# A change to a kernel

A Trainium2 kernel in Tile. Each change is traced through the code before it is run; then its result is given, and at the end why.

## The inputs

From the reference program:

~~~python
kernel_name = 'mk_cond_resid_d2_seqx_r4_6b83bc'
~~~

The reference program's inputs, by name, type and shape:

~~~text
x: float32 [16, 256, 256]
cond_8: float32 [16, 8]
L0_cond_W_up: float32 [8, 512, 256]
L0_cond_b_up: float32 [8, 512]
L0_cond_W_gate: float32 [8, 512, 256]
L0_cond_b_gate: float32 [8, 512]
L0_cond_W_down: float32 [8, 256, 512]
L0_cond_b_down: float32 [8, 256]
L1_cond_skill_gate: float32 [8, 256, 1024]
L1_cond_skill_up: float32 [8, 256, 1024]
L1_cond_skill_down: float32 [8, 1024, 256]
L1_cond_shared_gate: float32 [256, 1024]
L1_cond_shared_up: float32 [256, 1024]
L1_cond_shared_down: float32 [1024, 256]
~~~

## The kernel

This version passes the check below.

~~~python
from contextlib import ExitStack
from functools import partial
import concourse.bass as bass
import concourse.tile as tile
from concourse import mybir
from concourse._compat import with_exitstack
F32 = mybir.dt.float32
I32 = mybir.dt.int32
AF = mybir.ActivationFunctionType
ALU = mybir.AluOpType
AX = mybir.AxisListType
FLT_MAX = 3.4028234663852886e38
B, S, D, E = 16, 256, 256, 8
H0, H1 = 512, 1024
P = 128
KD = D // P
KPS = (H0 // P // 2, H1 // P // 2)
NPR = B // 2
NA = 2 * B
NP1 = (B - 1 - E + 1) // 2
NP2 = (NA - E) // 2
NS1, NS2 = B - 1 - 2 * NP1, NA - 2 * NP2
NF = 5
NB = 3
N2 = 2 * S
QW = 2 * 4 * P
QB = QW + 4
SCALE = 1.0 / 12
SPINS = 5
STEPS = (
    ("X", "A11", "B11"),
    ("Y", "A12", "B21"),
    ("X", "S2", "T2"),
    ("Q", "S1", "nT1"),
    ("X", "nS3", "nT3"),
    ("Y", "A22", "nT4"),
    ("Q", "nS4", "B22"),
)
OPENS = (True, True, False, True, False, True, False)
A_AT = {"A11": 0, "A12": 1, "A21": 2, "A22": 3}
S_AT = {"S1": 0, "S2": 1, "nS3": 2, "nS4": 3}
C11, C21, C12, C22 = range(4)
B_AT = {"B11": 0, "B21": 1, "T2": 2, "B22": 3, "nT1": 4, "nT3": 5, "nT4": 6}
UP, SINGLE_UP = 2, 8
@with_exitstack
def kernel_body(
    ctx: ExitStack,
    tc: tile.TileContext,
    x: bass.AP,
    cond: bass.AP,
    wq0: bass.AP,
    wd0: bass.AP,
    wq1: bass.AP,
    wd1: bass.AP,
    out: bass.AP,
):
    nc = tc.nc
    SP, POOL = mybir.EngineType.SP, mybir.EngineType.Pool
    ENGINES = [SP, POOL, *(getattr(mybir.EngineType, e) for e in ("PE", "DVE", "Activation"))]
    ctx.enter_context(tc.manual_schedule())
    const = ctx.enter_context(tc.tile_pool(name="const", bufs=1))
    dram = ctx.enter_context(tc.tile_pool(name="dram", bufs=1, space=bass.MemoryType.DRAM))
    ps = ctx.enter_context(tc.tile_pool(name="ps", bufs=1, space=bass.MemoryType.PSUM))
    x1d = dram.tile([B, P, KD, S], F32, name="x1d")
    RINGS = {
        "q": (6, QB), "s": (5, QB), "d": (2, 4 * KPS[1] * P), "ds": (2, 4 * KPS[1] * P),
        "c": (2, 8 * S), "bt": (7, 7 * S), "xt": (2, 7 * S), "xs": (2, KD * S), "cp": (6, N2),
        "as": (0, N2), "dz": (5, S), "ys": (3, 4 * S), "z": (1, 4 * S), "bq": (6, 4),
    }
    BANKS = {"X": 2, "Y": 2, "Q": 2, "A": 1, "B": 1}
    rings = {
        tag: [const.tile([P, width], F32, name=f"{tag}{i}") for i in range(n)]
        for tag, (n, width) in RINGS.items()
    }
    rings |= {
        tag: [ps.tile([P, N2], F32, name=f"{tag}{i}") for i in range(n)] for tag, n in BANKS.items()
    }
    turns = {tag: list(range(len(ring))) for tag, ring in rings.items()}
    spare = const.tile([P, 4 * KPS[1] * P], F32, name="spare")
    for i, (tag, at) in enumerate((("xs", 2), ("xs", 3), ("as", 0), ("as", 1))):
        rings[tag].insert(at, spare[:, i * N2 : (i + 1) * N2])
        turns[tag].append(at)
    rings["d"].append(spare)
    HELD = ("s", "d", "bt", "ys", "cp", "dz")
    turns |= {("later", tag): [] for tag in HELD}
    def take(tag, *shape, of=None):
        i = turns[tag].pop(0)
        if tag not in HELD:
            turns[tag].append(i)
        else:
            assert (tag, of) not in turns
            turns[tag, of] = i
        t = rings[tag][i]
        n = 1
        for d in shape:
            n *= d
        t = t[:, :n]
        if len(shape) == 1:
            return t
        names = "abcd"[: len(shape)]
        return t.rearrange(
            f"p ({' '.join(names)}) -> p {' '.join(names)}", **dict(zip(names, shape))
        )
    def when_free(tag, f):
        if turns[tag] and not turns["later", tag]:
            f()
        else:
            turns["later", tag].append(f)
    def give(tag, of):
        turns[tag].append(turns.pop((tag, of)))
        if turns["later", tag]:
            turns["later", tag].pop(0)()
    def bank(tag):
        return take(tag, N2)
    lg0 = const.tile([1, 1, E], F32, name="lg0")
    nc.sync.dma_start(lg0.rearrange("p b e -> p (b e)"), cond[:, :E])
    lg = const.tile([P, B, E], F32, name="lg")
    first_x = take("xs", KD, S)
    nc.sync.dma_start(first_x, x[0])
    nc.sync.dma_start(lg.rearrange("p b e -> p (b e)"), cond.partition_broadcast(P))
    idle = take("cp", N2, of="idle")
    nc.vector.memset(idle, 1.0)
    spin = bank("Y")
    for _ in range(SPINS):
        nc.tensor.matmul(spin, lhsT=idle[:, :P], rhs=idle, start=True, stop=True)
    give("cp", "idle")
    em8 = const.tile([P, E], F32, name="em8")
    for e in range(E):
        nc.vector.memset(em8[:, e : e + 1], float(e - E))
    em8b = em8.unsqueeze(1).to_broadcast([P, B, E])
    num = const.tile([P, NA], F32, name="num")
    for i in range(NA):
        nc.gpsimd.memset(num[:, i : i + 1], float(i))
    def over_experts(t):
        return t.unsqueeze(2).to_broadcast([P, B, E])
    ats = const.tile([P, NA], F32, name="ats")
    made = {}
    steps = [[]]
    class Recorder:
        def __getattr__(self, name):
            return lambda *args: steps[-1].append(partial(getattr(nc.vector, name), *args))
        @staticmethod
        def step():
            steps.append([])
    def step(v):
        if v is not nc.vector:
            v.step()
    def as_index(v, dst, src, shift, most):
        v.tensor_scalar(dst, src, float(shift), float(most), ALU.add, ALU.min)
    def first_largest(v, t, k, at):
        n, b = t.shape[0], t.shape[1]
        m = const.tile([n, b], F32, name=f"m_{k}")
        v.tensor_reduce(m, t, AX.X, ALU.max)
        cand = const.tile([n, b, E], F32, name=f"cand_{k}")
        v.tensor_tensor(cand, t, m.unsqueeze(2).to_broadcast([n, b, E]), ALU.is_equal)
        v.tensor_tensor(
            cand, cand, em8[:n].unsqueeze(1).to_broadcast([n, b, E]), ALU.mult
        )
        v.tensor_reduce(at, cand, AX.X, ALU.min)
        return m
    sq = [take(tag, KD, 2, S, of="sq") for tag in ("z", "ys")]
    def square(i, n):
        return sq[i].rearrange("p c t s -> p (c t s)")[:, : n * n].rearrange("p (i j) -> p i j", i=n)
    def order_of_work(v, n, at, layer):
        tt, red = v.tensor_tensor, v.tensor_reduce
        a, b = square(0, n), square(1, n)
        numn = num[:, :n]
        def rows(t):
            return t.unsqueeze(2).to_broadcast([P, n, n])
        def cols(t):
            return t.unsqueeze(1).to_broadcast([P, n, n])
        def small(name, dt=F32):
            return const.tile([P, n], dt, name=f"{name}_{layer}")
        count, rank, odd, key, pos = map(small, ("count", "rank", "odd", "key", "pos"))
        ri = small("ri", I32)
        tt(b, rows(numn), cols(numn), ALU.is_gt)
        step(v)
        tt(a, rows(at), cols(at), ALU.is_equal)
        step(v)
        red(count, a, AX.X, ALU.add)
        step(v)
        tt(a, a, b, ALU.mult)
        step(v)
        red(rank, a, AX.X, ALU.add)
        step(v)
        v.tensor_copy(ri, rank)
        v.tensor_single_scalar(ri, ri, 1, ALU.bitwise_and)
        v.tensor_copy(odd, ri)
        tt(count, count, rank, ALU.subtract)
        tt(count, count, odd, ALU.add)
        v.tensor_scalar(count, count, 1.0, 4096.0, ALU.is_equal, ALU.mult)
        v.scalar_tensor_tensor(key, at, float(n), numn, ALU.mult, ALU.add)
        tt(key, key, count, ALU.add)
        tt(a, rows(key), cols(key), ALU.is_gt)
        step(v)
        red(pos, a, AX.X, ALU.add)
        step(v)
        tt(a, rows(numn), cols(pos), ALU.is_equal)
        step(v)
        def sorted_(dst, x):
            tt(b, a, x, ALU.mult)
            step(v)
            red(dst, b, AX.X, ALU.add)
            step(v)
        t = small("t")
        sorted_(t, cols(at))
        as_index(v, exs[layer], t, E, E - 1)
        made[layer, "e"] = len(steps)
        i = num[:, :B].unsqueeze(1).unsqueeze(1).to_broadcast([P, n, n // B, B])
        a4, b4 = (q.rearrange("p s (k b) -> p s k b", b=B) for q in (a, b))
        tt(b4, a4, i, ALU.mult)
        step(v)
        red(t, b, AX.X, ALU.add)
        step(v)
        as_index(v, bs[layer], t, 0, B - 1)
        made[layer, "b"] = len(steps)
        red(more, count, AX.X, ALU.add)
        step(v)
        v.tensor_scalar(more, more, -1.0 / (2 * 4096), E / 2, ALU.mult, ALU.add)
        v.tensor_scalar(more_i[layer], more, 0.0, float(MOST[layer]), ALU.max, ALU.min)
        if layer:
            sorted_(wsort, cols(wts.rearrange("p k b -> p (k b)")))
            v.tensor_scalar(nwsort, wsort, -1.0, None, ALU.mult)
    exs = [const.tile([P, n], I32, name=f"exs_{i}") for i, n in enumerate((B, NA))]
    bs = [const.tile([P, n], I32, name=f"bs_{i}") for i, n in enumerate((B, NA))]
    wsort = const.tile([P, NA], F32, name="wsort")
    nwsort = const.tile([P, NA], F32, name="nwsort")
    wts = const.tile([P, 2, B], F32, name="wts")
    more = const.tile([P, 1], F32, name="more")
    MOST = ((NS1 - 1) // 2, NS2 // 2)
    more_i = [const.tile([P, 1], I32, name=f"more_{i}") for i in range(2)]
    at1, at2 = ats[:, :B], ats[:, B:]
    def choices(v):
        tt, red = v.tensor_tensor, v.tensor_reduce
        hot = [const.tile([P, B, E], F32, name=f"hot_{k}") for k in range(2)]
        tt(hot[0], em8b, over_experts(at1), ALU.is_equal)
        step(v)
        lg2 = const.tile([P, B, E], F32, name="lg2")
        v.tensor_scalar(lg2, hot[0], -2.0, 1.0, ALU.mult, ALU.add)
        step(v)
        v.scalar_tensor_tensor(lg2, lg2, FLT_MAX, lg, ALU.mult, ALU.min)
        step(v)
        first_largest(v, lg2, 2, at2)
        step(v)
        tt(hot[1], em8b, over_experts(at2), ALU.is_equal)
        step(v)
        v.tensor_scalar(ats, ats, float(-E), -1.0, ALU.max, ALU.min)
        tot = const.tile([P, B], F32, name="tot")
        red(tot, rw, AX.X, ALU.add)
        step(v)
        v.reciprocal(tot, tot)
        tt(rw, rw, over_experts(tot), ALU.mult)
        step(v)
        for k in range(2):
            tt(hot[k], rw, hot[k], ALU.mult)
            step(v)
            red(wts[:, k, :], hot[k], AX.X, ALU.add)
            step(v)
        den = const.tile([P, B], F32, name="den")
        tt(den, wts[:, 0, :], wts[:, 1, :], ALU.add)
        v.reciprocal(den, den)
        step(v)
        wsc = const.tile([P, 2, B], F32, name="wsc")
        for k in range(2):
            tt(wts[:, k, :], wts[:, k, :], den, ALU.mult)
        v.tensor_scalar(wsc, wts, SCALE, None, ALU.mult)
        v.scalar_tensor_tensor(wts, wts, 1.0 - SCALE, wsc, ALU.mult, ALU.add)
        step(v)
        order_of_work(v, NA, ats, 1)
    at0 = const.tile([1, 1], F32, name="at0")
    idx0 = const.tile([1, 1], I32, name="idx0")
    first_largest(nc.vector, lg0, 0, at0)
    as_index(nc.vector, idx0, at0, E, E - 1)
    def held(t, i, most, engine=SP):
        return nc.values_load(
            t[0:1, i : i + 1],
            engines=[engine],
            min_val=0,
            max_val=most,
            skip_runtime_bounds_check_because="held between 0 and the largest index when it is made",
        )
    class Unit:
        def __init__(self, n, layer, at, batches_at=None):
            self.n, self.layer, self.at, self.batches_at = n, layer, at, batches_at
            self.kp = KPS[layer]
            self.q, self.s = {}, {}
            self.d_from = "s" if layer == 0 and self.width == 1 else "d"
            self.acts = []
        def expert(self):
            if self.at is None:
                return E
            if not hasattr(self, "e"):
                assert not self.layer or line.routed >= made[1, "e"]
                self.e = held(exs[self.layer], self.at, E - 1)
            return self.e
        def batch(self, t, engine=SP):
            if self.batches_at is None:
                assert not self.layer or line.routed >= made[1, "b"]
                return held(bs[self.layer], self.at + t, B - 1, engine)
            at = self.batches_at[t]
            return 0 if at == B - 1 else held(bs[0], at, B - 1, engine)
        def row(self, a, t, engine=SP):
            return a[bass.ds(self.batch(t, engine), 1)].rearrange("b p c s -> (b p) c s")
        def weight(self, t, sign=1):
            v = wsort if sign > 0 else nwsort
            return v[:, self.at + t : self.at + t + 1]
        def load_q(self, j, parts=1, behind=False):
            t = take("q", QB)
            if behind:
                nc.vector.memset(t[:1, 0:1], 0.0)
                nc.gpsimd.memset(t[:1, 1:2], 0.0)
                nc.scalar.activation(t[:1, 2:3], num[:1, :1], AF.Copy)
            w = (wq0, wq1)[self.layer]
            src = w[bass.ds(self.expert(), 1), j].rearrange("e p f -> (e p) f")
            width = src.shape[1]
            cuts = [0, QW // 2, width] if parts == 2 else [0, width]
            for lo, hi in zip(cuts, cuts[1:]):
                nc.sync.dma_start(t[:, lo:hi], src[:, lo:hi])
            self.q[j] = t[:, :QW].rearrange("p (m k h) -> p m k h", m=2, k=4)
            self.bq = getattr(self, "bq", {}) | {j: t[:, QW:]}
        def load_d(self):
            blocks = 4 * self.kp * P
            t = take(self.d_from, QB if self.d_from == "s" else 4 * KPS[1] * P, of=self)
            w = (wd0, wd1)[self.layer]
            src = w[bass.ds(self.expert(), 1)].rearrange("e p f -> (e p) f")
            nc.sync.dma_start(t[:, : src.shape[1]], src)
            self.d = t[:, :blocks].rearrange("p (k j h) -> p k j h", k=4, j=self.kp)
            if not self.layer:
                self.bd = t[:, blocks : blocks + KD]
        def load_x(self):
            src = (x, x1d)[self.layer]
            if self.width == 1:
                t = take("xs", KD, S)
            elif self.layer:
                t = take("xt", 7, S)
            else:
                t = take("bt", 7, S, of=self)
            for i in range(self.width):
                nc.sync.dma_start(t[:, 2 * i : 2 * i + 2, :], self.row(src, i))
            self.xt = t
        def done(self, ys):
            line.results.append((self.layer, lambda: self.send(ys)))
            if self is shared[-2]:
                line.send()
        def send(self, ys):
            for t in range(self.width):
                b = self.batch(t, POOL if self.layer else SP)
                def row(a):
                    return a[bass.ds(b, 1)].rearrange("b p c s -> (b p) c s")
                if self.layer:
                    nc.gpsimd.dma_start(row(out), ys[:, :, t, :], accum_op=ALU.add)
                else:
                    nc.sync.dma_start(row(x1d), ys[:, :, t, :])
                    nc.sync.dma_start(row(out), ys[:, :, t, :])
            if self.layer or self.width == 2:
                give("ys", self)
    class Pair(Unit):
        width, last = 2, False
        first, step = 18, None
        def sums_x(self):
            self.x = {n: self.xt[:, i, :] for n, i in B_AT.items()}
            if not self.layer:
                self.x["T2"] = take("dz", S, of=(self, "T2"))
            self.sums_b(self.xt, self.x["T2"])
        @staticmethod
        def sums_b(t, t2):
            tt = nc.vector.tensor_tensor
            tt(t[:, 4:6, :], t[:, 0:3:2, :], t[:, 2:4, :], ALU.subtract)
            tt(t2, t[:, C22, :], t[:, 4, :], ALU.add)
            tt(t[:, 6, :], t[:, C21, :], t2, ALU.subtract)
        @staticmethod
        def sums_a(a, s):
            tt = nc.gpsimd.tensor_tensor
            tt(s("S1"), a("A21"), a("A22"), ALU.add)
            tt(s("S2"), s("S1"), a("A11"), ALU.subtract)
            tt(s("nS3"), a("A21"), a("A11"), ALU.subtract)
            tt(s("nS4"), s("S2"), a("A12"), ALU.subtract)
        def sums_q(self, j):
            s = take("s", QB, of=(self, j))
            s = s[:, :QW].rearrange("p (m k h) -> p m k h", m=2, k=4)
            q = self.q[j]
            self.sums_a(lambda n: q[:, :, A_AT[n], :], lambda n: s[:, :, S_AT[n], :])
            self.s[j] = s
            if not self.layer:
                b = take("bq", 4)
                nc.gpsimd.tensor_copy(b, self.bq[j])
                self.bq[j] = b
        def sums_d(self):
            s = take("ds", 4, KPS[1], P)
            s = s[:, :, : self.kp]
            d = self.d
            self.sums_a(lambda n: d[:, A_AT[n]], lambda n: s[:, S_AT[n]])
            self.ds = s
        def load_z(self):
            self.z = take("z", KD, 2, S)
            self.stores = [], []
            self.out = [self.row(out, t, e) for t, e in enumerate((SP, mybir.EngineType.Activation))]
            for t in range(2):
                nc.sync.dma_start(self.z[:, :, t, :], self.row(out, t))
        def start(self):
            self.banks, self.copies, self.c = {}, {}, {}
        def copy(self, j, n):
            t = take("cp", N2, of=(self, n, j))
            nc.scalar.activation(t, self.banks["X", j], AF.Copy)
            self.copies[n, j] = t
        def combine(self, j, block, n, tag, op):
            nc.vector.tensor_tensor(
                self.c[j][:, block].rearrange("p m s -> p (m s)"),
                self.copies[n, j], self.banks[tag, j], op,
            )
            if block != C22:
                give("cp", (self, n, j))
        def up(self, j, k):
            tag, a, b = STEPS[k]
            if k == 0:
                self.c[j] = take("c", 4, 2, S)
            if OPENS[k]:
                self.banks[tag, j] = bank(tag)
            for m in range(2):
                nc.tensor.matmul(
                    self.banks[tag, j][:, bass.ts(m, S)],
                    lhsT=self.q[j][:, m, A_AT[a], :] if a in A_AT else self.s[j][:, m, S_AT[a], :],
                    rhs=self.x[b],
                    start=OPENS[k] and m == 0,
                    stop=True,
                    skip_group_check=True,
                )
            if k == 0:
                self.copy(j, "u1")
            elif k == 1:
                self.combine(j, C11, "u1", "Y", ALU.add)
            elif k == 2:
                if not self.layer and j == self.kp - 1:
                    give("dz", (self, "T2"))
                self.copy(j, "u2")
            elif k == 4:
                self.copy(j, "u3")
                self.combine(j, C22, "u3", "Q", ALU.subtract)
            elif k == 5:
                self.combine(j, C21, "u3", "Y", ALU.add)
            elif k == 6:
                self.combine(j, C12, "u2", "Q", ALU.subtract)
                give("s", (self, j))
        def act(self, j):
            t = take("bt", 7, S, of=(self, j))
            u, v = self.c[j][:, :, 0, :], self.c[j][:, :, 1, :]
            if self.layer:
                nc.scalar.activation(u, u, AF.Gelu_apprx_tanh)
                nc.vector.tensor_tensor(t[:, 0:4, :], u, v, ALU.mult)
            else:
                b = self.bq[j]
                for half in range(2):
                    k = slice(half, 4, 2)
                    bu, bg = b[:, half : half + 1], b[:, 2 + half : 3 + half]
                    nc.scalar.activation(u[:, k], u[:, k], AF.Silu, bias=bu)
                    nc.vector.scalar_tensor_tensor(t[:, k], v[:, k], bg, u[:, k], ALU.add, ALU.mult)
            self.acts.append(t)
        def act_sums(self, j):
            t = self.acts[j]
            self.sums_b(t, t[:, 2, :])
        def down(self, k):
            tag, a, b = STEPS[k]
            if k == 0:
                self.ys = take("ys", KD, 2, S, of=self)
            if OPENS[k]:
                self.banks[tag] = bank({"X": "A", "Q": "B", "Y": "Y"}[tag])
            src = self.d[:, A_AT[a]] if a in A_AT else self.ds[:, S_AT[a]]
            d = self.banks[tag][:, :S]
            for j in range(self.kp):
                nc.tensor.matmul(
                    d,
                    lhsT=src[:, j, :],
                    rhs=self.acts[j][:, B_AT[b], :],
                    start=OPENS[k] and j == 0,
                    stop=j == self.kp - 1,
                    skip_group_check=True,
                )
            def early(block):
                c, t = block % 2, block // 2
                e = take("dz", S, of=(self, block))
                self.copies[block] = e
                src = self.banks["X"][:, :S]
                if self.last:
                    nc.vector.tensor_tensor(e, self.z[:, c, t, :], src, ALU.add)
                elif not self.layer:
                    nc.vector.scalar_tensor_tensor(
                        e, src, self.bd[:, c : c + 1], self.xt[:, block, :], ALU.add, ALU.add
                    )
                else:
                    w = 1.0 if self.at is None else self.weight(t)
                    nc.scalar.activation(e, src, AF.Copy, scale=w)
            def late(block, tag, sign):
                c, t = block % 2, block // 2
                e, src = self.copies[block], self.banks[tag][:, :S]
                dst = self.ys[:, c, t, :]
                if self.layer and self.at is not None:
                    nc.vector.scalar_tensor_tensor(
                        dst, src, self.weight(t, sign), e, ALU.mult, ALU.add
                    )
                else:
                    nc.vector.tensor_tensor(dst, e, src, ALU.add if sign > 0 else ALU.subtract)
                if self.last:
                    queue = (nc.sync, nc.scalar)[t]
                    store = queue.dma_start(self.out[t][:, c, :], dst)
                    for other in self.stores[1 - t]:
                        tc.declare_no_dep(store.ins, other.ins, reason="another batch")
                    self.stores[t].append(store)
                give("dz", (self, block))
            if k == 0:
                early(C11)
            elif k == 1:
                late(C11, "Y", 1)
            elif k == 2:
                early(C12)
            elif k == 4:
                early(C22)
                early(C21)
                late(C22, "Q", -1)
            elif k == 5:
                late(C21, "Y", 1)
            elif k == 6:
                late(C12, "Q", -1)
                give("d", self)
                for j in range(self.kp):
                    give("bt", (self, j))
                if not self.layer:
                    give("bt", self)
                if not self.last:
                    self.done(self.ys)
        def run(self, line, among):
            self.start()
            for j in range(self.kp):
                line.quarter(self, j)
                for k in range(6):
                    line.main(UP, lambda j=j, k=k: self.up(j, k))
                line.later(2 * UP, lambda j=j: self.up(j, 6))
                line.later(
                    3 * UP, lambda j=j: when_free("bt", lambda: self.act(j))
                )
                line.later(6 * UP, lambda j=j: self.act_sums(j))
                for f in among[j] if j < len(among) else ():
                    f()
            step = self.step or (6 if self.layer else 3)
            for k in range(7):
                line.later(self.first + step * k, lambda k=k: self.down(k))
    class Single(Unit):
        width, po_bank = 1, "Y"
        def up(self, j):
            other = "Q" if self.layer or j % 2 == 0 else "Y"
            pu = [bank("X"), bank(other)]
            for m, dst in enumerate(pu):
                for half in range(2):
                    for c in range(KD):
                        nc.tensor.matmul(
                            dst[:, bass.ts(half, S)],
                            lhsT=self.q[j][:, m, 2 * half + c, :],
                            rhs=self.xt[:, c, :],
                            start=(c == 0),
                            stop=(c == KD - 1),
                        )
            gel = take("cp", N2, of=(self, "gel"))
            if self.layer:
                act = take("cp", N2, of=(self, j))
                nc.scalar.activation(gel, pu[0], AF.Gelu_apprx_tanh)
                nc.vector.tensor_tensor(act, gel, pu[1], ALU.mult)
            else:
                act = take("as", N2)
                b = self.bq[j]
                for half in range(2):
                    cols = bass.ts(half, S)
                    bu, bg = b[:, half : half + 1], b[:, 2 + half : 3 + half]
                    nc.scalar.activation(gel[:, cols], pu[0][:, cols], AF.Silu, bias=bu)
                    nc.vector.scalar_tensor_tensor(
                        act[:, cols], pu[1][:, cols], bg, gel[:, cols], ALU.add, ALU.mult
                    )
            give("cp", (self, "gel"))
            self.acts.append(act)
        def down(self, j):
            if j == 0:
                self.po = bank(self.po_bank)
            for half in range(2):
                for c in range(KD):
                    nc.tensor.matmul(
                        self.po[:, bass.ts(c, S)],
                        lhsT=self.d[:, 2 * c + half, j, :],
                        rhs=self.acts[j][:, bass.ts(half, S)],
                        start=(j == 0 and half == 0 and c == 0),
                        stop=(j == self.kp - 1 and half == 1),
                        skip_group_check=True,
                    )
            if self.layer:
                give("cp", (self, j))
            if j < self.kp - 1:
                return
            if self.layer:
                give("d", self)
                ys = take("ys", KD, 1, S, of=self)
                nc.scalar.activation(
                    ys.rearrange("p c t s -> p (c t s)"), self.po, AF.Copy, scale=self.weight(0)
                )
                self.done(ys)
            else:
                give("s", self)
                for c in range(KD):
                    xv = self.xt[:, c, :]
                    nc.vector.scalar_tensor_tensor(
                        xv, self.po[:, bass.ts(c, S)], self.bd[:, c : c + 1], xv, ALU.add, ALU.add
                    )
                self.done(self.xt.unsqueeze(2))
        def piece(self, line, j, among=False):
            line.quarter(self, j)
            if among or not self.layer:
                self.up(j)
            else:
                line.main(SINGLE_UP, lambda: self.up(j))
            if self.layer:
                line.later(SINGLE_UP, lambda: self.down(j))
        def ups(self):
            for j in range(self.kp):
                self.piece(line, j)
        def downs(self):
            for j in range(self.kp):
                self.down(j)
    class First(Single):
        def expert(self):
            if not hasattr(self, "e"):
                self.e = held(idx0, 0, E - 1)
            return self.e
        def batch(self, t, engine=SP):
            return 0
    names = iter(range(1000))
    l0_first = First(next(names), 0, B - 1)
    l0_one = Single(next(names), 0, B - 2)
    l0_pairs = [Pair(next(names), 0, 2 * i) for i in range(NP1)]
    l0_more = [Pair(next(names), 0, 2 * NP1 + 2 * i) for i in range(MOST[0])]
    l0_ones = [Single(next(names), 0, 2 * NP1 + i) for i in range(NS1 - 1)]
    l0_one.po_bank = "A"
    shared = [Pair(next(names), 1, None, (2 * i, 2 * i + 1)) for i in range(NPR)]
    pairs = [Pair(next(names), 1, 2 * i) for i in range(NP2)]
    more_pairs = [Pair(next(names), 1, 2 * NP2 + 2 * i) for i in range(MOST[1])]
    ones = [Single(next(names), 1, 2 * NP2 + i) for i in range(NS2)]
    shared[-1].last = True
    shared[-2].step = 7
    units = [l0_pairs[: NP1 - 2], [*pairs, *shared[NF : NPR - NB]]]
    tails = [l0_pairs[NP1 - 2 :], shared[-NB : 1 - NB]]
    among = {
        u: [[] for _ in range(u.kp)] for u in [*l0_pairs, *l0_more, *pairs, *more_pairs, *shared]
    }
    among[l0_pairs[0]][0].append(l0_one.downs)
    everything = [l0_first, l0_one, *l0_ones, *ones, *among]
    def in_order(units):
        order = []
        for u in units:
            for j in range(u.kp):
                order.append((u, j))
                for p in among[u][j] if u.width == 2 else ():
                    one = p.func.__self__ if isinstance(p, partial) else p.__self__
                    if isinstance(p, partial):
                        order.append((one, p.args[1]))
                    elif p == one.ups:
                        order += [(one, i) for i in range(one.kp)]
        return order
    quarters = [(u, j) for u in (l0_first, l0_one) for j in range(u.kp)]
    quarters += in_order(units[0] + tails[0])
    Q_AHEAD, S_AHEAD = 5, 3
    class Line:
        def __init__(self):
            self.clock, self.waiting, self.at, self.results = 0, [], -1, []
            self.routed = 0
        def main(self, time, f):
            f()
            self.clock += time
            self.flush(self.clock)
        def later(self, after, f):
            self.waiting.append((self.clock + after, len(self.waiting), f))
        def flush(self, until):
            while True:
                due = [w for w in self.waiting if w[0] <= until]
                if not due:
                    return
                first = min(due, key=lambda w: w[0])
                self.waiting.remove(first)
                first[2]()
        def ahead(self, i):
            at = dict(enumerate(quarters))
            if i + Q_AHEAD in at:
                u, j = at[i + Q_AHEAD]
                u.load_q(j)
            if i + S_AHEAD in at:
                u, j = at[i + S_AHEAD]
                if u.width == 2:
                    when_free("s", lambda u=u, j=j: u.sums_q(j))
                if j == 0:
                    if u.width == 2 and not u.layer:
                        when_free("bt", u.load_x)
                    else:
                        if u.layer:
                            self.send(0)
                        u.load_x()
            if i + 1 in at:
                u, j = at[i + 1]
                if u.width == 2 and j == 0:
                    u.sums_x()
            if i < 0:
                return
            u, j = at[i]
            pair0 = u.width == 2 and not u.layer
            if j == pair0 and u is not l0_first:
                when_free(u.d_from, u.load_d)
            if pair0 and j:
                self.later(12, u.sums_d)
            elif u.width == 2 and j == 2:
                u.sums_d()
            if u is shared[-1] and j == 2:
                u.load_z()
        def quarter(self, unit, j):
            self.at += 1
            assert quarters[self.at] == (unit, j)
            self.ahead(self.at)
            self.send()
            for layer in range(2):
                u = units[layer][-1]
                if (unit, j) == (u, u.kp - 2):
                    self.announce(layer)
            for _ in range(self.routes(unit, j)):
                self.route()
        def announce(self, layer):
            n = MOST[layer] + 1
            self.arm = nc.values_load(
                more_i[layer][0:1, 0:1],
                min_val=0,
                max_val=n - 1,
                skip_runtime_bounds_check_because="held between 0 and the largest",
            )
            self.hint = tc.switch_hint(dict.fromkeys(ENGINES, self.arm), n)
        def routes(self, unit, j):
            if not unit.layer:
                return {2: 5, 3: 2}.get(self.at, 0)
            return int(j < 3)
        def route(self):
            if self.routed < len(steps):
                for f in steps[self.routed]:
                    f()
                self.routed += 1
        def send(self, upto=1):
            for layer, f in self.results:
                if layer <= upto:
                    f()
            self.results = [(layer, f) for layer, f in self.results if layer > upto]
    line = Line()
    l0_first.xt = first_x
    for j in range(l0_first.kp):
        l0_first.load_q(j, 2)
    l0_first.load_d()
    m1 = first_largest(nc.vector, lg, 1, at1)
    rw = const.tile([P, B, E], F32, name="rw")
    nc.vector.tensor_tensor(rw, lg, over_experts(m1), ALU.subtract)
    nc.scalar.activation(rw, rw, AF.Exp)
    sort1 = const.tile([P, B], F32, name="sort1")
    nc.vector.tensor_scalar(sort1, at1, float(-E), -1.0, ALU.max, ALU.min)
    nc.vector.memset(sort1[:, 0:1], 0.0)
    order_of_work(nc.vector, B, sort1, 0)
    choices(Recorder())
    steps.append([partial(give, "ys", "sq")])
    for j in range(2):
        l0_one.load_q(j)
    l0_one.load_x()
    l0_pairs[0].load_q(0)
    line.at = 0
    l0_first.up(0)
    line.ahead(0)
    for _ in range(6):
        line.route()
    line.at = 1
    l0_first.up(1)
    line.ahead(1)
    l0_first.downs()
    l0_one.ups()
    def run(units):
        for u in units:
            if u.width == 2:
                u.run(line, among[u])
            else:
                for j in range(u.kp):
                    u.piece(line, j)
    def copied(d):
        return {k: v.copy() if isinstance(v, (list, dict)) else v for k, v in d.items()}
    def arms(layer):
        objects = [turns, *(vars(u) for u in (line, *everything))]
        entry = [copied(o) for o in objects]
        order = quarters.copy()
        for k in tc.Switch(line.arm, MOST[layer] + 1, hint=line.hint):
            for o, d in zip(objects, entry):
                o.clear()
                o.update(copied(d))
            quarters[:] = order
            yield k
    def follow(common, units):
        quarters[common - 4 :] = in_order(units)
        u, j = quarters[common]
        u.load_q(j, behind=True)
    run(units[0])
    for k in arms(0):
        common = len(quarters)
        mid = [*tails[0]]
        for i, u in enumerate(shared[:NF]):
            mid.append(u)
            if i < k:
                mid.append(l0_more[i])
                u.step = 4
        places = [a for u in mid for a in among[u]]
        for a in places:
            a.clear()
        pieces = [p for u in l0_ones[2 * k :] for p in (u.ups, u.downs)]
        for a, p in zip(places[3:], pieces):
            a.append(p)
        follow(common, [*mid, *units[1], *tails[1]])
        run([*mid, *units[1]])
        while line.routed < len(steps):
            line.route()
        for k in arms(1):
            common = len(quarters)
            left = ones[2 * k :]
            rest = [*tails[1], *left[:-1], *more_pairs[:k], *shared[1 - NB :]]
            turns["xs"], turns["d"] = [0, 1], [*turns["d"], 2]
            for u in rest:
                among[u] = [[] for _ in range(u.kp)]
            if left:
                host = rest[len(left)]
                for j in range(host.kp):
                    among[host][j].append(partial(left[-1].piece, line, j, among=True))
                left[-1].po_bank, left[0].po_bank = "A", "B"
                shared[-NB].first = 24
            follow(common, rest)
            run(rest)
            line.flush(1 << 30)
            line.send()
def kernel(**inputs):
    import numpy as np
    import concourse.bacc as bacc
    from concourse.bass_utils import run_bass_kernel_spmd
    a = {k: np.asarray(v) for k, v in inputs.items()}
    def with_shared(w, s):
        return np.concatenate([a[w], a[s][None]], axis=0)
    def quarters(ws, kp):
        w = np.stack(ws)
        w = w.reshape(2, -1, KD, P, 2, kp, P).transpose(1, 5, 3, 0, 4, 2, 6)
        return w.reshape(-1, kp, P, QW)
    def downs(w, kp):
        w = w.reshape(-1, 2, kp, P, KD, P).transpose(0, 3, 4, 1, 2, 5)
        return w.reshape(-1, P, 4 * kp * P)
    bq = np.stack([a["L0_cond_b_up"], a["L0_cond_b_gate"]]).reshape(2, E, 2, KPS[0], P)
    bq = bq.transpose(1, 3, 4, 0, 2).reshape(E, KPS[0], P, 4)
    up0, gate0, down0 = (np.swapaxes(a[f"L0_cond_W_{n}"], 1, 2) for n in ("up", "gate", "down"))
    bd = a["L0_cond_b_down"].reshape(E, KD, P).transpose(0, 2, 1)
    wq1 = quarters(
        [
            with_shared("L1_cond_skill_gate", "L1_cond_shared_gate"),
            with_shared("L1_cond_skill_up", "L1_cond_shared_up"),
        ],
        KPS[1],
    )
    wd1 = with_shared("L1_cond_skill_down", "L1_cond_shared_down")
    x = a["x"].reshape(B, S, KD, P).transpose(0, 3, 2, 1)
    arrays = {
        "x_dram": x,
        "cond_dram": a["cond_8"].reshape(1, B * E),
        "wq0_dram": np.concatenate([quarters([up0, gate0], KPS[0]), bq], axis=-1),
        "wd0_dram": np.concatenate([downs(down0, KPS[0]), bd], axis=-1),
        "wq1_dram": wq1,
        "wd1_dram": downs(wd1, KPS[1]),
    }
    arrays = {k: np.ascontiguousarray(v) for k, v in arrays.items()}
    nc = bacc.Bacc("TRN2", target_bir_lowering=False, num_devices=1)
    args = [
        nc.dram_tensor(k, v.shape, mybir.dt.from_np(v.dtype), kind="ExternalInput").ap()
        for k, v in arrays.items()
    ]
    args.append(nc.dram_tensor("out_dram", (B, P, KD, S), F32, kind="ExternalOutput").ap())
    with tile.TileContext(nc) as tc:
        kernel_body(tc, *args)
    r = run_bass_kernel_spmd(nc, [arrays], core_ids=[0])
    y = r.results[0]["out_dram"]
    return np.ascontiguousarray(y.transpose(0, 3, 2, 1)).reshape(B, S, D)
~~~

## The check

Each version is built for the chip and then run in the instruction-level simulator with its race detector on. The run must end, and the outputs must be finite and agree with the reference within bounds. A version can fail by a data race, a semaphore race, a deadlock, NaN or inf, wrong values, a read of memory that it has not written, or a refusal by the build. The simulator fills memory that was never written with NaN and refuses most reads of bytes that still belong to an earlier tile. Tile gives a tile its slot at its first write; tiles of one tag take their slots in the order in which the code first writes them, while other ready work may be reordered; a deadlock over slots is found when the kernel is built.

## Change 1, to the kernel above

~~~diff
--- before.py
+++ after.py
@@ -62,6 +62,8 @@
     dram = ctx.enter_context(tc.tile_pool(name="dram", bufs=1, space=bass.MemoryType.DRAM))
     ps = ctx.enter_context(tc.tile_pool(name="ps", bufs=1, space=bass.MemoryType.PSUM))
     x1d = dram.tile([B, P, KD, S], F32, name="x1d")
+    qsums = [dram.tile([P, QW], F32, name=f"qsums{j}") for j in range(KPS[1])]
+    dsums = dram.tile([P, 4 * KPS[1] * P], F32, name="dsums")
     RINGS = {
         "q": (6, QB), "s": (5, QB), "d": (2, 4 * KPS[1] * P), "ds": (2, 4 * KPS[1] * P),
         "c": (2, 8 * S), "bt": (7, 7 * S), "xt": (2, 7 * S), "xs": (2, KD * S), "cp": (6, N2),
@@ -361,13 +363,16 @@
             self.x = {n: self.xt[:, i, :] for n, i in B_AT.items()}
             if not self.layer:
                 self.x["T2"] = take("dz", S, of=(self, "T2"))
-            self.sums_b(self.xt, self.x["T2"])
+            for i, f in enumerate(self.sums_b(self.xt, self.x["T2"])):
+                line.later(2 + 4 * i, f)
         @staticmethod
         def sums_b(t, t2):
             tt = nc.vector.tensor_tensor
-            tt(t[:, 4:6, :], t[:, 0:3:2, :], t[:, 2:4, :], ALU.subtract)
-            tt(t2, t[:, C22, :], t[:, 4, :], ALU.add)
-            tt(t[:, 6, :], t[:, C21, :], t2, ALU.subtract)
+            return (
+                lambda: tt(t[:, 4:6, :], t[:, 0:3:2, :], t[:, 2:4, :], ALU.subtract),
+                lambda: tt(t2, t[:, C22, :], t[:, 4, :], ALU.add),
+                lambda: tt(t[:, 6, :], t[:, C21, :], t2, ALU.subtract),
+            )
         @staticmethod
         def sums_a(a, s):
             tt = nc.gpsimd.tensor_tensor
@@ -377,20 +382,31 @@
             tt(s("nS4"), s("S2"), a("A12"), ALU.subtract)
         def sums_q(self, j):
             s = take("s", QB, of=(self, j))
-            s = s[:, :QW].rearrange("p (m k h) -> p m k h", m=2, k=4)
+            flat = s[:, :QW]
+            s = flat.rearrange("p (m k h) -> p m k h", m=2, k=4)
+            self.s[j] = s
+            if self.at is None and self is not shared[0]:
+                nc.sync.dma_start(flat, qsums[j])
+                return
             q = self.q[j]
             self.sums_a(lambda n: q[:, :, A_AT[n], :], lambda n: s[:, :, S_AT[n], :])
-            self.s[j] = s
+            if self is shared[0]:
+                nc.gpsimd.dma_start(qsums[j], flat)
             if not self.layer:
                 b = take("bq", 4)
                 nc.gpsimd.tensor_copy(b, self.bq[j])
                 self.bq[j] = b
         def sums_d(self):
             s = take("ds", 4, KPS[1], P)
-            s = s[:, :, : self.kp]
-            d = self.d
+            self.ds = s[:, :, : self.kp]
+            flat = s.rearrange("p k j h -> p (k j h)")
+            if self.at is None and self is not shared[0]:
+                nc.sync.dma_start(flat, dsums)
+                return
+            d, s = self.d, self.ds
             self.sums_a(lambda n: d[:, A_AT[n]], lambda n: s[:, S_AT[n]])
-            self.ds = s
+            if self is shared[0]:
+                nc.gpsimd.dma_start(dsums, flat)
         def load_z(self):
             self.z = take("z", KD, 2, S)
             self.stores = [], []
@@ -457,7 +473,8 @@
             self.acts.append(t)
         def act_sums(self, j):
             t = self.acts[j]
-            self.sums_b(t, t[:, 2, :])
+            for f in self.sums_b(t, t[:, 2, :]):
+                f()
         def down(self, k):
             tag, a, b = STEPS[k]
             if k == 0:
@@ -642,7 +659,7 @@
     shared[-1].last = True
     shared[-2].step = 7
     units = [l0_pairs[: NP1 - 2], [*pairs, *shared[NF : NPR - NB]]]
-    tails = [l0_pairs[NP1 - 2 :], shared[-NB : 1 - NB]]
+    tails = [[l0_pairs[NP1 - 2], shared[0]], shared[-NB : 1 - NB]]
     among = {
         u: [[] for _ in range(u.kp)] for u in [*l0_pairs, *l0_more, *pairs, *more_pairs, *shared]
     }
@@ -795,31 +812,31 @@
                 o.update(copied(d))
             quarters[:] = order
             yield k
-    def follow(common, units):
-        quarters[common - 4 :] = in_order(units)
-        u, j = quarters[common]
-        u.load_q(j, behind=True)
+    def follow(units):
+        known, start = len(quarters), line.at + 1
+        quarters[start:] = in_order(units)
+        if known == start + Q_AHEAD - 1:
+            u, j = quarters[known]
+            u.load_q(j, behind=True)
     run(units[0])
     for k in arms(0):
-        common = len(quarters)
-        mid = [*tails[0]]
+        mid, further = [l0_pairs[-2]], [l0_pairs[-1], *l0_more[:k]]
         for i, u in enumerate(shared[:NF]):
             mid.append(u)
-            if i < k:
-                mid.append(l0_more[i])
+            if i < len(further):
+                mid.append(further[i])
                 u.step = 4
         places = [a for u in mid for a in among[u]]
         for a in places:
             a.clear()
         pieces = [p for u in l0_ones[2 * k :] for p in (u.ups, u.downs)]
-        for a, p in zip(places[3:], pieces):
+        for a, p in zip(places[8:], pieces):
             a.append(p)
-        follow(common, [*mid, *units[1], *tails[1]])
+        follow([*mid, *units[1], *tails[1]])
         run([*mid, *units[1]])
         while line.routed < len(steps):
             line.route()
         for k in arms(1):
-            common = len(quarters)
             left = ones[2 * k :]
             rest = [*tails[1], *left[:-1], *more_pairs[:k], *shared[1 - NB :]]
             turns["xs"], turns["d"] = [0, 1], [*turns["d"], 2]
@@ -831,7 +848,7 @@
                     among[host][j].append(partial(left[-1].piece, line, j, among=True))
                 left[-1].po_bank, left[0].po_bank = "A", "B"
                 shared[-NB].first = 24
-            follow(common, rest)
+            follow(rest)
             run(rest)
             line.flush(1 << 30)
             line.send()
~~~

### Trace

1. The hunks, in order.
- New DRAM tiles `qsums0..3` ([128, 1024]) and `dsums` ([128, 2048]), in pool `dram`.
- `sums_x` no longer issues the three VectorE sums at once. It queues them with `line.later(2 + 4 * i, f)`, which touches `xt` slices 4:6 and 6 and the `dz` slot of `T2`.
- `sums_b` returns three lambdas.
- `sums_q` and `sums_d`: `shared[0]` stores its sums to DRAM, and later shared pairs load them by DMA into rings `s` and `ds`.
- `act_sums` calls the lambdas directly.
- `tails[0]` becomes `[l0_pairs[2], shared[0]]`.
- `follow` derives its cut from `line.at` and makes the "behind" load conditional.
- Order of `mid`: pairs[2], shared[0], pairs[3], shared[1], and so on; single pieces start at `places[8:]`.

2. Constants. B=16 and E=8 give NP1=4, NP2=12, NS1=7, NS2=8, MOST=(3, 4) and KPS=(2, 4). The opening `quarters` are 0-1 `l0_first`, 2-3 `l0_one`, 4-5 `l0_pairs[0]`, 6-7 `l0_pairs[1]`, 8-9 `l0_pairs[2]`, 10-13 `shared[0]`. The entry `l0_one.downs` in `among` adds no quarter, since `in_order` expands only `ups` and partials.

3. `follow`. After `run(units[0])`, `line.at` is 7, so start=8 and known=14. The test `known == start + Q_AHEAD - 1` compares 14 with 12 and is false. No load is missed, because `ahead(7)` already called `load_q` for index 12, `shared[0]` quarter 2. Index 13 is loaded by `ahead(8)` inside the arm. Places 0-7 cover pairs[2] (2), shared[0] (4) and pairs[3] (2), so the single pieces begin at shared[1] and the prefix agrees in all arms. At the second switch four quarters of `shared[5]` remain, known equals start+4, and the load is issued. This hunk closes.

4. `qsums` and `dsums`. The writes are `nc.gpsimd.dma_start(qsums[j], flat)` after GpSimd has made all four blocks. The widths agree: QW = 1024, and `dsums` is 2048 columns against `ds` 4*4*128 = 2048. For `shared[0]`, kp=4, so `s[:, :, : self.kp]` covers the whole ring slot and no unwritten column is stored. `shared[1]` reads under the same names later in code. The DRAM tiles are tracked, so that read waits for the store's completion. No dtype changes, so the SP load is an ordinary HWDGE copy. This closes.

5. The delayed sums, middle trip. For `l0_pairs[1]`, `sums_x` is called by `ahead(5)` at clock t. The sums fall due at t+2, t+6 and t+10. Quarter 5 runs six `line.main(UP, ...)` calls and ends at t+12, so all three are flushed before quarter 6. This closes for any pair preceded by a quarter that moves the clock.

6. The delayed sums, first trip. `l0_pairs[0]` is index 4, so `sums_x` is called by `ahead(3)`, from `l0_one.ups()` through `piece` and `line.quarter`. Does quarter 3 move the clock? `piece` takes `if among or not self.layer: self.up(j)`. Layer 0 goes there directly, without `line.main`. `l0_first.up` and `l0_first.downs` do not move it either. The clock is therefore 0 at `ahead(3)` and still 0 when quarter 4 begins. The sums are due at 2, 6 and 10.

7. Quarter 4 by hand; `main` runs `f()` first, then advances and flushes.
- k=0 at clock 0 reads B11 (loaded); clock 2, sum 0 is issued and writes `t[:, 4:6]`.
- k=1 at clock 2 reads B21 (loaded); clock 4, nothing is due.
- k=2 at clock 4 is `("X", "S2", "T2")`: its matmul takes `rhs=self.x["T2"]`, the `dz` slot.
- Only afterwards is the clock 6 and sum 1, `tt(t2, t[:, C22, :], t[:, 4, :], ALU.add)`, issued.
- k=3 reads nT1 and k=4 reads nT3; both were written at clock 2. k=5 at clock 10 reads nT4, issued when the clock became 10, in time.
Thus the k=2 matmul precedes the write of T2 in the code.

8. Could something earlier have written that slot? `take("dz", S, of=(self, "T2"))` by `l0_pairs[0]` pops index 0 of ring `dz`, the first `take` of `dz` anywhere. Other takes are in `early` and in later `sums_x` calls; the ring is not memset, and the `spare` inserts concern `xs`, `as` and `d`. So `dz0` has never been written, and has no slot by first write, when TensorE reads it. Dependency tracking cannot help: the later write becomes a write after a read. In the old code `self.sums_b(...)` wrote it inside `sums_x`. The fault is certain on every schedule.

9. `shared[0]` moved forward. It begins at index 10, so `load_x` runs in `ahead(7)` after `self.send(0)`. It reads `x1d` rows `bs[0][0]` and `bs[0][1]`, the rows that `l0_pairs[0]` (at=0) produces. Let c be the clock at the end of quarter 5. `down(6)` of that pair is due at `first + step * 6` = 18 + 3*6 = c+36, and only it calls `done`. `ahead(7)` runs at c+12, after quarter 6 only. No result of the pair is in `line.results`, so the rows of `x1d` are unwritten at the load. In the old order `shared[0]` was index 12 at the earliest, so it loaded no earlier than `ahead(9)` at c+36, just after the flush. This is a second certain read of unwritten bytes, in DRAM, later than step 7.

10. Remaining places. `shared[0]` needs ring `d` at index 10, clock c+48. Pairs[1] returns its slot at c+60 and `when_free` holds the load until then; `sums_d` at index 12 finds it. Ring `bt` reaches seven around pairs[3] (shared[0] 4, pairs[3] 3), and further takes queue through `when_free`. `act_sums` runs all three lambdas on the spot, as formerly. No SBUF or PSUM growth occurs. These close.

11. Weighing. Two certain faults exist. The first met is the matmul of `l0_pairs[0]` at k=2, which reads `dz0` before any write to it; the load of `x1d` rows before their store follows. Both are reads of never-written memory. NaN could be the symptom by which the simulator shows it, and the build could object to reading a tile that no write has placed. The forecast is the unwritten read itself.

Verdict before the run: it reads memory that it has not written, or goes out of bounds (chance of passing: 3 in 100).

### Result

The version read memory that it had not written, or went out of bounds.

~~~text
RuntimeError: Attempt to read data for sbuf tensor dz0_105 (id: 40) accessed memory that's uninitialized
~~~

## Trying a fix

Step 7 found it: `dz0_105` is the `dz0` of `T2`, read at k=2 before its delayed sum. A repair must issue outstanding sums before a pair runs, also after unclocked `among=True` pieces. Step 9's early load, and `pairs[0]` after `l0_more[2]`, need later loads.

~~~diff
--- before.py
+++ after.py
@@ -364,6 +364,10 @@
             if not self.layer:
                 self.x["T2"] = take("dz", S, of=(self, "T2"))
-            for i, f in enumerate(self.sums_b(self.xt, self.x["T2"])):
-                line.later(2 + 4 * i, f)
+            self.sums = list(self.sums_b(self.xt, self.x["T2"]))
+            for i in range(len(self.sums)):
+                line.later(2 + 4 * i, self.next_sum)
+        def next_sum(self):
+            if self.sums:
+                self.sums.pop(0)()
         @staticmethod
         def sums_b(t, t2):
@@ -547,4 +551,6 @@
         def run(self, line, among):
             self.start()
+            while self.sums:
+                self.next_sum()
             for j in range(self.kp):
                 line.quarter(self, j)
@@ -711,5 +717,5 @@
                     if u.width == 2 and not u.layer:
                         when_free("bt", u.load_x)
-                    else:
+                    elif u not in (shared[0], pairs[0]):
                         if u.layer:
                             self.send(0)
@@ -718,4 +724,7 @@
                 u, j = at[i + 1]
                 if u.width == 2 and j == 0:
+                    if u in (shared[0], pairs[0]):
+                        self.send(0)
+                        u.load_x()
                     u.sums_x()
             if i < 0:
~~~

Every sum now precedes its pair's first matmul. `shared[0]` loads in `ahead(9)` at clock 60, after `down(6)` of `l0_pairs[0]` and `send(0)`; `pairs[0]` likewise follows `l0_more[2]` by 36. Later entries in `line.waiting` find an empty list, and arms copy that list. The `xt` ring keeps its order, and no space is added. The remaining risk is ring pressure or a race from the reordered units, so a pass is likely. Chance of passing: 80 in 100.

The patched version passed the check.

The pass confirms the combined patch; the patched version was not run on a chip. It cures the unwritten read. It gives up the spacing of sums still pending at `start`, and the three-quarter lead of two loads. No run tested the load hunks alone or showed which arm ran. "must issue outstanding sums before a pair runs" is too strong: T2 is needed by k=2, nT4 by k=5.

## Why change 1 failed

The deciding rule comes from the code: issue order puts the reader before its only writer, and tracking then orders the write after the read. The earlier passing kernel called `self.sums_b(...)` at once, inside `sums_x`. The message names no instruction, but in the code nothing except the matmuls of this k=2 step reads `dz0` before its first write. On a chip, by the code, the matmul would take whatever bytes the slot held, so results would be harmed (not run).

The trace in hindsight. The cause was the right one. Steps 6 to 8 decided it, and they hold on a recount.

Step 5 is too broad. A layer-1 single's quarter moves the clock by `SINGLE_UP` = 8 only, so the third sum, due at +10, is still pending when the next pair begins; it is issued after that pair's k=0, ahead of its reader at k=5, so this does no harm. The last single, run with `among=True` inside its host, leaves the clock still. The pair after the host would then read its raw third block as T2 before the sum (not run). Draining the sums at the start of `run` covers both.

Step 9 recounts correctly: c is 24, `ahead(7)` runs at 36, `down(6)` at 60. It missed a like case: in the arm with three extra pairs, `l0_more[2]` stands just before `shared[4]`, so the load of `pairs[0]` would come 12 after that pair's last quarter and its `down(6)` at 36. The patched version moves both loads to one quarter ahead, but the failing run stopped at the earlier fault and so shows nothing of either. Step 11's doubt about a build refusal was not borne out: the message is of a read of uninitialized memory.

To carry over. When producer instructions are moved onto a deferred clock, compute the clock at every call site, including units that do not advance it, and compare each due time with the issue of the first reader.
